# A change to a kernel

A Trainium2 kernel in raw Bass. Each change is traced through the code before it is run; then its result is given, and at the end why.

## The inputs

From the reference program:

~~~python
kernel_name = 'mk_gnn_ffn_d2_gnn_r32_13c8d6'
~~~

The reference program's inputs, by name, type and shape:

~~~text
x: float32 [3125, 256]
src: int32 [53125]
dst: int32 [53125]
edge_attr_16: float32 [53125, 16]
L0_gnn_mW1: float32 [528, 512]
L0_gnn_mb1: float32 [512]
L0_gnn_mW2: float32 [512, 256]
L0_gnn_mb2: float32 [256]
L0_gnn_uW1: float32 [512, 512]
L0_gnn_ub1: float32 [512]
L0_gnn_uW2: float32 [512, 256]
L0_gnn_ub2: float32 [256]
L0_ffn_sW1: float32 [256, 256]
L0_ffn_sb1: float32 [256]
L0_ffn_sW2: float32 [256, 128]
L0_ffn_sb2: float32 [128]
L0_ffn_sW3: float32 [128, 256]
L0_ffn_sb3: float32 [256]
L0_ffn_eW1: float32 [4, 256, 128]
L0_ffn_eb1: float32 [4, 128]
L0_ffn_eW2: float32 [4, 128, 64]
L0_ffn_eb2: float32 [4, 64]
L0_ffn_eW3: float32 [4, 64, 256]
L0_ffn_eb3: float32 [4, 256]
L0_ffn_gW: float32 [256, 4]
L0_ffn_gb: float32 [4]
L1_gnn_W_l1: float32 [256, 256]
L1_gnn_b1: float32 [256]
L1_gnn_W_r1: float32 [256, 256]
L1_gnn_W_l2: float32 [256, 256]
L1_gnn_b2: float32 [256]
L1_gnn_W_r2: float32 [256, 256]
L1_ffn_attention_mask: float32 [8, 1, 1, 128]
L1_ffn_wr: float32 [256, 1]
L1_ffn_br: float32 [1]
L1_ffn_w1: float32 [256, 1024]
L1_ffn_b1: float32 [1024]
L1_ffn_w2: float32 [1024, 256]
L1_ffn_b2: float32 [256]
~~~

## The kernel

This version passes the check below. Parts that the changes do not touch are left out, as marked.

~~~python
from contextlib import ExitStack
import concourse.bass as bass
from concourse import mybir
ALU = mybir.AluOpType
ACT = mybir.ActivationFunctionType
AX = mybir.AxisListType
F32 = mybir.dt.float32
F32R = mybir.dt.float32r
F16 = mybir.dt.float16
BF16 = mybir.dt.bfloat16
I32 = mybir.dt.int32
U32 = mybir.dt.uint32
I16 = mybir.dt.int16
P = 128
N_NODES = 3125
D = 256
KD = D // P
HID = 512
KH = HID // P
N_EDGES = 53125
EDGE_DIM = 16
NT = -(-N_NODES // P)
NPAD = NT * P
EC = -(-N_EDGES // P)
EPAD = EC * P
GROUP = 2 * P
NG = (N_EDGES + NT * (GROUP - 1)) // GROUP
NSLOT = NG * GROUP
NCOL = 2 * NG
REC = 2 + 2 * EDGE_DIM
# ... lines 31 to 35 left out
PIECES = 2 * KD + CH
# ... lines 37 to 40 left out
class Mem:
    def __init__(self, nc, ctx, prefix=""):
        self.nc, self.ctx, self.prefix, self.sems = nc, ctx, prefix, []
    def sb(self, name, shape, dt=F32):
        return self.ctx.enter_context(self.nc.sbuf_tensor(self.prefix + name, shape, dt))
    def ps(self, name, shape, dt=F32):
        return self.ctx.enter_context(self.nc.psum_tensor(self.prefix + name, shape, dt))
    def sem(self, name):
        self.sems.append(self.nc.alloc_semaphore(self.prefix + name))
        return self.sems[-1]
    def clear_sems(self):
        for sem in self.sems:
            self.nc.sync.sem_clear(sem)
            self.nc.release_semaphore(sem)
class Chain:
    def __init__(self, eng, sem):
        self.eng, self.sem, self.n = eng, sem, 0
    def link(self, ins):
        ins.then_inc(self.sem, 1)
        self.n += 1
        self.eng.wait_ge(self.sem, self.n)
# ... lines 62 to 65 left out
def load_ahead(eng, load, store, after_first=None):
# ... lines 67 to 75 left out
def wait_past(eng, sem, count):
    if not (isinstance(count, int) and count == 0):
        eng.wait_ge(sem, count)
def layer_norm_chunk(dve, done, at, x, xn, stats, small):
    for t in range(CH):
        dve.bn_stats(stats[:, t, :], x[:, t, :]).then_inc(done, 1)
    dve.wait_ge(done, at + CH)
# ... lines 83 to 86 left out
    dve.wait_ge(done, at + CH + 3)
# ... lines 88 to 90 left out
    dve.wait_ge(done, at + CH + 6)
    dve.scalar_tensor_tensor(out=var, in0=diff2, scalar=0.25, in1=var, op0=ALU.mult, op1=ALU.add).then_inc(done, 1)
    dve.wait_ge(done, at + CH + 7)
    bits = rstd.bitcast(I32)
    dve.tensor_scalar(bits, var.bitcast(I32), 1, None, ALU.logical_shift_right).then_inc(done, 1)
    dve.wait_ge(done, at + CH + 8)
    dve.tensor_scalar(bits, bits, -1.0, float(0x5F3759DF), ALU.mult, ALU.add).then_inc(done, 1)
    for n in range(NEWTON):
        first = at + CH + 9 + 4 * n
        dve.wait_ge(done, first)
        dve.tensor_tensor(diff, rstd, rstd, ALU.mult).then_inc(done, 1)
        dve.wait_ge(done, first + 1)
        dve.tensor_tensor(diff, diff, var, ALU.mult).then_inc(done, 1)
        dve.wait_ge(done, first + 2)
        dve.tensor_scalar(diff, diff, -0.5, 1.5, ALU.mult, ALU.add).then_inc(done, 1)
        dve.wait_ge(done, first + 3)
        dve.tensor_tensor(rstd, rstd, diff, ALU.mult).then_inc(done, 1)
    dve.wait_ge(done, at + CH + 9 + 4 * NEWTON)
# ... lines 109 to 136 left out
def stage_prepare(nc, C, A, S):
    with ExitStack() as ctx:
# ... lines 139 to 151 left out
        zero = m.sb("zero", [P, 1])
# ... lines 153 to 184 left out
        acc = [m.ps(f"acc{k}", [P, HID]) for k in range(2)]
# ... lines 186 to 192 left out
        s_cnt, s_sum = m.sem("s_cnt"), m.sem("s_sum")
# ... lines 194 to 197 left out
        s_lane, s_hot, s_hot_used, s_table = m.sem("s_lane"), m.sem("s_hot"), m.sem("s_hot_used"), m.sem("s_table")
        s_bkt, s_bkt_out, s_bkt_in = m.sem("s_bkt"), m.sem("s_bkt_out"), m.sem("s_bkt_in")
        s_w, s_x = m.sem("s_w"), [m.sem(f"s_x{b}") for b in range(2)]
# ... lines 201 to 207 left out
        with nc.Block() as block:
            @block.sync
            def _(sp):
# ... lines 211 to 223 left out
                for c in range(NCH):
# ... lines 225 to 231 left out
                    for t in range(CH * c, CH * c + CH):
                        sp.wait_ge(s_p, t + 1)
                        sp.dma_start(S.p[bass.ds(t * P, P), :], p_out[t % 2][:, :]).then_inc(s_pst[t % 2], 16)
                        sp.wait_ge(s_q, t + 1)
                        sp.dma_start(S.q[bass.ds(t * P, P), :], q_out[t % 2][:, :]).then_inc(s_qst[t % 2], 16)
# ... lines 237 to 242 left out
            def _(pool):
                pool.memset(fill[:, :, 0:1], -1.0).then_inc(s_fill, 1)
                pool.memset(fill[:, :, 1:2].bitcast(U32), 0).then_inc(s_fill, 1)
# ... lines 246 to 269 left out
            def _(act):
                act.wait_ge(s_attr, 16)
                for n in range(APARTS):
                    part = slice(n * (EC // APARTS), (n + 1) * (EC // APARTS))
                    act.activation(recs[:, part, 2:2 + EDGE_DIM].bitcast(F32R),
                                   attr[:, :].rearrange("p (c w) -> p c w", w=EDGE_DIM)[:, part, :],
                                   ACT.Copy).then_inc(s_high, 1)
                act.wait_ge(s_bkt, 1)
                act.dma_start(S.bucket.rearrange("(p j) -> p j", j=2), bkt_i[0:NG // 2, :]).then_inc(s_bkt_out, 16)
                act.wait_ge(s_bkt_out, 16)
                act.dma_start(C.bucket[0:1, 0, :], S.bucket.rearrange("(a k) -> a k", a=1)).then_inc(s_bkt_in, 16)
                act.wait_ge(s_bkt, 2)
                act.dma_start(S.bucket2.rearrange("(p j) -> p j", j=2), bkt_i[0:NG // 2, :]).then_inc(s_bkt_out, 16)
                act.wait_ge(s_bkt_out, 32)
                act.dma_start(C.bucket[0:1, 1, :], S.bucket2.rearrange("(a k) -> a k", a=1)).then_inc(s_bkt_in, 16)
                for c in range(NCH):
                    if c > 0:
                        act.wait_ge(s_xtst, 16 * c)
                    for k in range(KD):
                        for h in range(2):
                            n, w = halves(k, h)
                            act.wait_ge(s_tr, 4 * c + n + 1)
                            act.activation(xtc[:, k, 4 * P * h:4 * P * h + w], tr[h][:, 0:w],
                                           ACT.Copy).then_inc(s_xt, 1)
                    for t in range(CH * c, CH * c + CH):
# ... lines 295 to 297 left out
                        act.activation(p_out[t % 2][:, :], pq[0][t % 2][:, :], ACT.Copy).then_inc(s_p, 1)
                        if t >= 2:
                            act.wait_ge(s_qst[t % 2], 16 * (t // 2))
                        act.activation(q_out[t % 2][:, :], pq[1][t % 2][:, :], ACT.Copy).then_inc(s_q, 1)
                act.wait_ge(s_bkt_in, 32)
            @block.vector
            def _(dve):
# ... lines 305 to 309 left out
                for k in range(2):
# ... lines 311 to 313 left out
                    for b in range(NT):
                        dve.tensor_scalar(member[:, b, :], hi16[k][:, :], float(b), None, ALU.is_equal).then_inc(s_dve, 1)
                    step.n += NT
                    dve.wait_ge(s_dve, step.n)
                    if k == 0:
                        dve.sem_inc(s_members, 1)
# ... lines 320 to 323 left out
                    dve.tensor_tensor(cnt[:, 0:1], ends[:, 0:1], zero[:, :], ALU.add).then_inc(s_dve, 1)
# ... lines 325 to 327 left out
                    dve.sem_inc(s_cnt, 1)
# ... lines 329 to 337 left out
                    dve.wait_ge(s_sum, k + 1)
# ... lines 339 to 355 left out
                    dve.sem_inc(s_bkt, 1)
# ... lines 357 to 359 left out
                    if k == 0:
                        dve.sem_inc(s_order, 1)
# ... lines 362 to 378 left out
                def hot(g):
# ... lines 380 to 382 left out
                    dve.tensor_tensor(lane_one[g % 2][:, :, :, :], iota.to_broadcast([P, TC, 1, P]),
                                      lane[:, cols, :].rearrange("p c (a b) -> p c a b", a=1).to_broadcast([P, TC, 1, P]),
                                      ALU.is_equal).then_inc(s_lane, 1)
                    for j in range(TC):
                        dve.tensor_scalar(col_hot[b][:, j, :], C.iota_h[:, :], col[:, TC * g + j:TC * g + j + 1], None,
                                          ALU.is_equal).then_inc(s_dve, 1)
                    step.n += TC
                    dve.wait_ge(s_lane, g + 1)
                    dve.tensor_tensor(lane_hot[b][:, :, :, :], lane_one[g % 2][:, :, :, :].to_broadcast([P, TC, 2, P]),
                                      val[:, cols, :, :].to_broadcast([P, TC, 2, P]), ALU.mult).then_inc(s_hot, 1)
# ... lines 393 to 400 left out
            def _(pe):
                for k in range(2):
                    pe.wait_ge(s_cnt, k + 1)
                    pe.matmul(acc[0][:, 0:NT], C.before[:, :], cnt[:, :], start=True, stop=True)
                    pe.matmul(acc[1][:, 0:NT], C.ones[:, :], cnt[:, :], start=True, stop=True).then_inc(s_sum, 1)
# ... lines 406 to 409 left out
                def place(g):
                    b = g % TBUF
                    pe.wait_ge(s_hot, g + 1)
# ... lines 413 to 444 left out
                def piece(n):
                    c, at = divmod(n, PIECES)
# ... lines 447 to 456 left out
def stage_edge_network(nc, C, A, S):
    with ExitStack() as ctx:
        m = Mem(nc, ctx)
        GB, TB = 4, 8
        G, T = 2 * GB, 2 * TB
        NI = NG // G
# ... lines 463 to 467 left out
        wide = [m.sb(f"wide{b}", [P, 2, P]) for b in range(2)]
        hot = [m.sb(f"hot{b}", [P, 2, P]) for b in range(4)]
# ... lines 470 to 474 left out
        p_sum = [m.ps(f"p_sum{b}", [P, HID]) for b in range(2)]
        deg_g = m.sb("deg_g", [P, G])
        s_p, s_p_high, s_p_low = [m.sem(f"e_p{c}") for c in range(NCH)], m.sem("e_p_high"), m.sem("e_p_low")
        s_w, s_rec = m.sem("e_w"), [m.sem(f"e_rec{b}") for b in range(2)]
        s_gath = [m.sem(f"e_gath{b}") for b in range(TB)]
        s_init, s_agg_zero, s_prep = m.sem("e_init"), m.sem("e_agg_zero"), m.sem("e_prep")
        s_wide, s_hot, s_tr, s_trs = m.sem("e_wide"), m.sem("e_hot"), m.sem("e_tr"), m.sem("e_trs")
        s_h, s_add, s_relu, s_sum, s_acc = (
# ... lines 483 to 488 left out
        def edges(i, step):
# ... lines 490 to 492 left out
            step(NI - 1, False, True)
        with nc.Block() as block:
            @block.sync
            def _(sp):
# ... lines 497 to 506 left out
                with sp.Fori(1, NI) as i:
                    for b in range(2):
                        sp.wait_ge(s_add, T * i + TB * b - TB)
                        sp.dma_start(rb[b][:, :, :], recs_v[:, bass.ds(G * i + GB * b, GB), :]).then_inc(s_rec[b], 16)
            @block.gpsimd
            def _(pool):
                pool.memset(w_c[:, :], 0.0).then_inc(s_init, 1)
                pool.memset(C.deg_src[:, :], 0.0).then_inc(s_init, 1)
                for b in range(2):
                    pool.memset(wide[b][:, :, 64:66], 1.0).then_inc(s_init, 1)
                    pool.memset(wide[b][:, :, 66:P], 0.0).then_inc(s_init, 1)
                def gathers(i, first, last):
                    for b in range(2):
                        pool.wait_ge(s_rec[b], 16 * i + 16)
                        pool.nop(nofuse=True)
                        for r in range(TB):
                            if not (first and b == 0):
                                pool.wait_ge(s_add, T * i + TB * b - TB + r + 1)
                                pool.nop(nofuse=True)
                            at = (r % 2) * REC + 1
                            pool.indirect_dma_start(
                                qg[r][:, :], None, S.q[:, :],
                                bass.IndirectOffsetOnAxis(ap=rb[b][:, r // 2, at:at + 1].bitcast(U32), axis=0)
                            ).then_inc(s_gath[r], 16)
                edges(pool, gathers)
            @block.scalar
            def _(act):
                act.wait_ge(s_w, 96)
                act.activation(w_cat[:, :], w_c[:, :], ACT.Copy).then_inc(s_prep, 1)
                act.wait_ge(s_prep, 1)
                act.activation(w_ch[:, :], w_cat[:, :].bitcast(F32), ACT.Copy).then_inc(s_prep, 1)
                for c in range(NCH):
                    act.wait_ge(s_p[c], 16)
                    act.activation(p_hl[:, c * CH:(c + 1) * CH, 0, :], p_hl[:, c * CH:(c + 1) * CH, 1, :].bitcast(F32),
                                   ACT.Copy).then_inc(s_p_high, 1)
                act.wait_ge(s_init, 6)
                def widen(i, q):
# ... lines 544 to 546 left out
                    both = wide[q % 2][:, :, 0:64].rearrange("p j (h w) -> p j h w", h=2)
                    act.activation(both, src.rearrange("p j (a w) -> p j a w", a=1).to_broadcast([P, 2, 2, 32]),
                                   ACT.Copy).then_inc(s_wide, 1)
                def take(i, q):
                    act.wait_ge(s_tr, G * i + q + 1)
                    act.activation(trs[q % 2][:, 0:2, :], p_tr[q % 2][:, 0:2, :], ACT.Copy).then_inc(s_trs, 1)
                    act.activation(trs[q % 2][:, 2:4, :], p_tr[q % 2][:, 2:4, :], ACT.Copy,
                                   accum_out=deg_g[:, q:q + 1]).then_inc(s_trs, 1)
                def body(i, first, last):
                    if first:
                        widen(i, 0)
                        widen(i, 1)
                        take(i, 0)
                    for q in range(G):
                        if not (last and q >= G - 2):
                            widen(*ahead(i, q, 2))
                        if not (last and q == G - 1):
                            take(*ahead(i, q, 1))
                        for j in range(2):
                            t = 2 * q + j
                            act.wait_ge(s_add, T * i + t + 1)
                            act.activation(hb[t % 4][:, :], hb[t % 4][:, :], ACT.Relu).then_inc(s_relu, 1)
                edges(act, body)
            @block.vector
            def _(dve):
# ... lines 572 to 581 left out
                iota = C.iota_f[:, :].rearrange("p (a n) -> p a n", a=1)
                def one_hot(i, q):
                    b = q // GB
                    dve.wait_ge(s_rec[b], 16 * i + 16)
                    node = rb[b][:, q % GB, :].rearrange("p (j w) -> p j w", w=REC)[:, :, 0:1]
                    dve.tensor_tensor(hot[q % 4][:, :, :], iota.to_broadcast([P, 2, P]), node.to_broadcast([P, 2, P]),
                                      ALU.is_equal).then_inc(s_hot, 1)
                def accumulate(i, q, bucket):
                    dve.wait_ge(s_sum, G * i + q + 1)
                    wait_past(dve, s_acc, 2 * (G * i + q))
                    agg = C.agg[:, bass.ds(bucket, 1), :].rearrange("p a n -> p (a n)")
                    dve.tensor_tensor(agg, p_sum[q % 2][:, :], agg, ALU.add).then_inc(s_acc, 1)
                    deg = C.deg_src[:, bass.ds(bucket, 1)]
                    dve.tensor_tensor(deg, deg_g[:, q:q + 1], deg, ALU.add).then_inc(s_acc, 1)
                def body(i, first, last):
                    if first:
                        dve.wait_ge(s_init, 6)
                        dve.wait_ge(s_agg_zero, 1)
                        one_hot(i, 0)
                        one_hot(i, 1)
                    for q in range(G):
                        if q > 0 and not (first and q < 2):
                            accumulate(*behind(i, q, 2), buckets.pop(0))
                        if not (last and q >= G - 2):
                            if not (first and q < 2):
                                dve.wait_ge(s_sum, G * i + q - 1)
                            one_hot(*ahead(i, q, 2))
                        for j in range(2):
                            t = 2 * q + j
                            dve.wait_ge(s_h, T * i + t + 1)
                            dve.wait_ge(s_gath[t % TB], 16 * (2 * i + t // TB) + 16)
                            dve.tensor_tensor(hb[t % 4][:, :], p_h[t % 4][:, :], qg[t % TB][:, :],
                                              ALU.add).then_inc(s_add, 1)
                        if q == 0:
                            since = 0 if first else G * i - 2
                            count = G - 2 if first else G + 2 if last else G
                            buckets = list(load_buckets(nc, dve, C.bucket[0:1, 0, bass.ds(since, count)]))
                            if not first:
                                accumulate(i - 1, G - 2, buckets.pop(0))
                    if last:
                        for q in (G - 2, G - 1):
                            accumulate(i, q, buckets.pop(0))
                edges(dve, body)
            @block.tensor
            def _(pe):
                def transposes(i, q):
                    pe.wait_ge(s_wide, G * i + q + 1)
                    pe.wait_ge(s_hot, G * i + q + 1)
                    for j in range(2):
                        pe.transpose(p_tr[q % 2][:, j, :], wide[q % 2][:, j, :], C.ident[:, :])
                    for j in range(2):
                        last = pe.transpose(p_tr[q % 2][:, 2 + j, :], hot[q % 4][:, j, :], C.ident[:, :])
                    last.then_inc(s_tr, 1)
                def hidden(i, q, bucket, first):
                    pe.wait_ge(s_trs, 2 * (G * i + q) + 2)
                    for j in range(2):
                        t = 2 * q + j
                        if not (first and t < 4):
                            pe.wait_ge(s_add, T * i + t - 3)
                        for h in range(2):
                            pe.matmul(p_h[t % 4][:, :], trs[q % 2][:, 2 + j, :],
                                      p_hl[:, bass.ds(bucket, 1), h, :].rearrange("p a n -> p (a n)"),
# ... lines 644 to 646 left out
                def sums(i, q, first):
                    if not (first and q < 2):
                        pe.wait_ge(s_acc, 2 * (G * i + q) - 2)
                    for j in range(2):
                        t = 2 * q + j
                        pe.wait_ge(s_relu, T * i + t + 1)
                        last = pe.matmul(p_sum[q % 2][:, :], hot[q % 4][:, j, :], hb[t % 4][:, :],
                                         start=(j == 0), stop=(j == 1))
                    last.then_inc(s_sum, 1)
                def body(i, first, last):
                    if first:
                        pe.wait_ge(s_p_low, NCH)
                        pe.wait_ge(s_prep, 5)
                        transposes(i, 0)
                    for q in range(G):
                        if not (last and q == G - 1):
                            transposes(*ahead(i, q, 1))
                        if q == 0:
                            buckets = load_buckets(nc, pe, C.bucket[0:1, 0, bass.ds(G * i, G)])
                        hidden(i, q, buckets[q], first)
                        if q > 0:
                            sums(i, q - 1, first)
                        elif not first:
                            sums(i - 1, G - 1, False)
                    if last:
                        sums(i, G - 1, False)
# ... lines 673 to 678 stand in the diff
        self.full, self.empty, self.per = m.sem(f"{name}_full"), m.sem(f"{name}_empty"), per
    def to_fill(self, pe, c, g):
        n = len(self.banks)
        wait_past(pe, self.empty, self.per * c + (g - n + 1 if g >= n else 0))
        return self.banks[g % n]
    def to_take(self, eng, c, g):
        eng.wait_ge(self.full, self.per * c + g + 1)
        return self.banks[g % len(self.banks)]
HALVES = ((0, 3), (3, CH))
def transpose_chunk(pe, c, src, tr, ident, full, empty, blocks=KD):
    for k in range(blocks):
        for h, (a, b) in enumerate(HALVES):
            wait_past(pe, empty, 2 * blocks * c + (2 * k + h - 1 if k else 0))
            for t in range(a, b):
                last = pe.transpose(tr[h][:, (t - a) * P:(t - a + 1) * P], src[:, t, k * P:(k + 1) * P], ident)
            last.then_inc(full, 1)
def take_transposed(act, c, dst, tr, full, empty, blocks=KD):
    for k in range(blocks):
        for h, (a, b) in enumerate(HALVES):
            act.wait_ge(full, 2 * blocks * c + 2 * k + h + 1)
            act.activation(dst[:, k, a * P:b * P], tr[h][:, 0:(b - a) * P], ACT.Copy).then_inc(empty, 1)
def chunk(ap, c):
    return ap.rearrange("(t p) d -> p t d", p=P)[:, bass.ds(c * CH, CH), :]
def rows_on_partitions(w, p=P):
    return w.rearrange("(k p) n -> p k n", p=p)
def on_all(v):
    return v.rearrange("(a n) -> a n", a=1).to_broadcast([P, v.shape[0]])
def by_feature(v):
    return v.rearrange("(k p) -> p k", p=P)
def stage_update(nc, C, A, S):
    with ExitStack() as ctx:
# ... lines 710 to 712 left out
        deg = m.sb("deg", [P, NPAD])
        u1 = m.sb("u1", [P, KH, HID])
# ... lines 715 to 717 left out
        xT = m.sb("xT", [P, KD, CH * P])
# ... lines 719 to 725 left out
        agg = m.sb("agg_c", [P, CH, HID])
        s_agg = m.sem("u_agg")
        tr = [m.ps(f"u_tr{b}", [P, HID]) for b in range(2)]
        hidden, out = Banks(m, "u_h", 4, NA), Banks(m, "u_o", 2, NV)
        s_trf, s_tre = m.sem("u_trf"), m.sem("u_tre")
        s_w, s_zero, s_deg, s_degrow = m.sem("u_w"), m.sem("u_zero"), m.sem("u_deg"), m.sem("u_degrow")
        s_xT, s_x, s_r, s_ln = m.sem("u_xT"), m.sem("u_x"), m.sem("u_r"), m.sem("u_ln")
        s_st = m.sem("u_st")
        with nc.Block() as block:
            @block.sync
            def _(sp):
                sp.dma_start(S.deg.rearrange("(t p) -> p t", p=P), C.deg_src[:, :],
                             allow_slow_non_contiguous=True).then_inc(s_deg, 16)
                def biases():
                    sp.wait_ge(s_zero, 2)
# ... lines 741 to 743 left out
                def load(c):
                    wait_past(sp, s_trf, 2 * KH * c)
                    sp.dma_start(agg[:, :, :], C.agg[:, bass.ds(c * CH, CH), :]).then_inc(s_agg, 16)
# ... lines 747 to 750 left out
                    sp.dma_start(xT[:, :, :], S.xnT.rearrange("(k p) n -> p k n", p=P)[:, :, bass.ds(c * CH * P, CH * P)]
                                 ).then_inc(s_xT, 16)
# ... lines 753 to 759 left out
            def _(pool):
                pool.memset(b2[:, :], 0.0).then_inc(s_zero, 1)
                pool.memset(deg[:, :], 0.0).then_inc(s_zero, 1)
                pool.wait_ge(s_w, 112)
                for c in chunks(pool):
# ... lines 765 to 768 left out
                    pool.tensor_tensor(r[:, :, :], r[:, :, :], u2b[:, :, :].to_broadcast([P, CH, D]),
                                       ALU.add).then_inc(s_r, 1)
            @block.scalar
            def _(act):
# ... lines 773 to 777 left out
                for c in chunks(act):
# ... lines 779 to 781 left out
                    for k in range(KD):
                        for h, (a, b) in enumerate(HALVES):
                            g = 2 * k + h
                            src = hidden.to_take(act, c, g)
                            act.activation(msgT[:, k, a * P:b * P], src[:, 0:(b - a) * P], ACT.Copy).then_inc(hidden.empty, 1)
# ... lines 787 to 803 left out
            def _(pe):
                for c in chunks(pe):
# ... lines 806 to 810 left out
                    for k in range(KD):
                        for h, (a, b) in enumerate(HALVES):
# ... lines 813 to 816 left out
                            pe.matmul(dst, b2[:, k * P:(k + 1) * P], deg[:, bass.ds((c * CH + a) * P, (b - a) * P)],
                                      start=False, stop=True).then_inc(hidden.full, 1)
                    pe.wait_ge(s_xT, 16 * c + 16)
                    for k in range(KH):
                        for h, (a, b) in enumerate(HALVES):
                            dst = hidden.to_fill(pe, c, 2 * KD + 2 * k + h)[:, 0:(b - a) * P]
                            for j in range(KD):
                                pe.matmul(dst, u1[:, j, k * P:(k + 1) * P], xT[:, j, a * P:b * P], start=(j == 0), stop=False)
# ... lines 825 to 837 left out
def stage_experts(nc, C, A, S):
# ... lines 839 to 841 left out
    assert EH1 == P and SH2 == P and EH2 < P
    with ExitStack() as ctx:
# ... lines 844 to 852 left out
        xT = m.sb("m_xT", [P, KD, CH * P])
        h1, h2 = m.sb("h1", [P, KS, CH * P]), m.sb("h2", [P, CH * P])
        e1, e2 = m.sb("e1", [P, NE, CH * P]), m.sb("e2", [P, NE, CH * P])
        lg, ex, gt, key, first, second = (m.sb(f"g_{n}", [P, CH, NE]) for n in ("lg", "ex", "gt", "key", "first", "second"))
# ... lines 857 to 861 left out
        s_w, s_zero, s_x, s_trf, s_tre = (m.sem(f"m_{n}") for n in ("w", "zero", "x", "trf", "tre"))
# ... lines 863 to 867 left out
        with nc.Block() as block:
            @block.sync
            def _(sp):
                def weights():
# ... lines 872 to 876 left out
                    sp.wait_ge(s_zero, 2)
# ... lines 878 to 892 left out
            def _(pool):
                pool.memset(w_e3[64:P, :, :], 0.0).then_inc(s_zero, 1)
                pool.memset(e2[64:P, :, :], 0.0).then_inc(s_zero, 1)
                pool.wait_ge(s_zero, 2)
                pool.memset(e2[EH2:EH2 + 1, :, :], 1.0).then_inc(s_zero, 1)
                pool.wait_ge(s_zero, 3)
# ... lines 899 to 906 left out
            def _(act):
# ... lines 908 to 912 left out
                for c in chunks(act):
                    take_transposed(act, c, xT, tr, s_trf, s_tre)
                    if isinstance(c, int):
                        act.wait_ge(s_w, 16 * (13 + NE))
                        act.wait_ge(s_zero, 3)
# ... lines 918 to 932 left out
            def _(dve):
# ... lines 934 to 936 left out
                wide = [P, CH, NE]
                def gates(c):
                    n = [0]
                    def step(ins):
                        ins.then_inc(s_g, 1)
                        n[0] += 1
                        dve.wait_ge(s_g, GSTEPS * c + n[0])
# ... lines 944 to 950 left out
                    ins = dve.tensor_tensor(lg[:, :, :], logits, b_g[:, :, :].to_broadcast(wide), ALU.add)
                    step(ins)
                    dve.sem_inc(out.empty, 1)
                    step(dve.tensor_reduce(c1[:, :, 0], lg[:, :, :], AX.X, ALU.max))
                    dve.tensor_tensor(lg[:, :, :], lg[:, :, :], c1[:, :, :].to_broadcast(wide), ALU.subtract).then_inc(s_lg, 1)
# ... lines 956 to 958 left out
                    step(dve.tensor_tensor(gt[:, :, :], ex[:, :, :], c2[:, :, :].to_broadcast(wide), ALU.mult))
                    pick(gt, c1, first)
                    step(dve.scalar_tensor_tensor(out=gt[:, :, :], in0=first[:, :, :], scalar=-2.0, in1=gt[:, :, :],
# ... lines 962 to 968 left out
                    step(dve.tensor_tensor(first[:, :, :], first[:, :, :], c5[:, :, :].to_broadcast(wide), ALU.mult))
                    step(dve.tensor_tensor(second[:, :, :], second[:, :, :], c4[:, :, :].to_broadcast(wide), ALU.mult))
                    step(dve.tensor_tensor(gt[:, :, :], first[:, :, :], second[:, :, :], ALU.add))
                    step(dve.tensor_copy(key[:, :, :], gt[:, :, :]))
                    assert n[0] == GSTEPS, n[0]
                for c in chunks(dve):
# ... lines 975 to 978 left out
                    for t in range(CH):
                        for n in range(3):
# ... lines 981 to 992 left out
                            dve.sem_inc(out.empty, 1)
                    layer_norm_chunk(dve, s_ln, LN_STEPS * c, x2, xn2, stats, small)
            @block.tensor
            def _(pe):
                for c in chunks(pe):
# ... lines 998 to 1003 left out
                    for t in range(CH):
                        for j in range(KD):
                            last = pe.matmul(dst[:, t * NE:(t + 1) * NE], xT[:, j, t * P:(t + 1) * P], w_g[:, j, :],
                                             start=(t == 0 and j == 0), stop=(j == KD - 1), skip_group_check=True)
                    last.then_inc(out.full, 1)
                    for n, (kind, k) in enumerate(A_GROUPS):
# ... lines 1010 to 1014 left out
                        for h, (a, b) in enumerate(HALVES):
                            dst = hidden.to_fill(pe, c, 2 * n + h)[0:rows, 0:(b - a) * P]
                            if kind == "s1":
                                terms = [(w_s1[:, j, k * P:(k + 1) * P], xT[:, j, a * P:b * P]) for j in range(KD)]
                            elif kind == "e1":
                                terms = [(w_e1[:, k, j, :], xT[:, j, a * P:b * P]) for j in range(KD)]
# ... lines 1021 to 1039 left out
def stage_project(nc, C, A, S, layer):
    W_l = A.W_l1 if layer == 0 else A.W_l2
    with ExitStack() as ctx:
# ... lines 1043 to 1046 left out
        xT = m.sb("xT", [P, KD, CH * P])
        tr = [m.ps(f"tr{b}", [P, HID]) for b in range(2)]
        out = Banks(m, "o", 4, CH)
        s_w, s_x, s_trf, s_tre, s_h, s_y_st, s_xT_st = (
            m.sem(n) for n in ("w", "x", "trf", "tre", "h", "y_st", "xT_st"))
        HSTEPS = 3 + CH
        X = 16 if layer == 0 else 1
        with nc.Block() as block:
            @block.sync
            def _(sp):
# ... lines 1057 to 1062 left out
                def store(c):
                    sp.wait_ge(s_tre, 4 * c + 4)
                    sp.dma_start(S.xT.rearrange("(k p) n -> p k n", p=P)[:, :, bass.ds(c * CH * P, CH * P)],
                                 xT[:, :, :]).then_inc(s_xT_st, 16)
# ... lines 1067 to 1072 left out
            def _(act):
                for c in chunks(act):
# ... lines 1075 to 1080 left out
                    take_transposed(act, c, xT, tr, s_trf, s_tre)
            @block.vector
            def _(dve):
                def second_rows(c):
                    at = HSTEPS * c
                    dve.tensor_scalar(rdeg[:, :, :], C.nbr[:, bass.ds(c * CH, CH), D:D + 1], 1.0, None,
                                      ALU.max).then_inc(s_h, 1)
                    dve.wait_ge(s_h, at + 1)
                    dve.reciprocal(rdeg[:, :, :], rdeg[:, :, :]).then_inc(s_h, 1)
                    dve.wait_ge(s_h, at + 2)
                    wait_past(dve, s_x, c)
                    for t in range(CH):
                        tile = bass.ds(c * CH + t, 1)
                        dve.scalar_tensor_tensor(out=h[:, t, :], in0=C.nbr[:, tile, 0:D].rearrange("p a n -> p (a n)"),
                                                 scalar=rdeg[:, t, :], in1=C.z[:, tile, :].rearrange("p a n -> p (a n)"),
                                                 op0=ALU.mult, op1=ALU.add).then_inc(s_h, 1)
                    dve.wait_ge(s_h, at + 2 + CH)
                    dve.tensor_tensor(h[:, :, :], h[:, :, :], b_r[:, :, :].to_broadcast([P, CH, D]), ALU.add).then_inc(s_h, 1)
# ... lines 1099 to 1106 left out
                        products(c)
                else:
                    second_rows(0)
                    second_rows(1)
                    products(0)
                    with dve.Fori(1, NCH - 1) as c:
                        second_rows(c + 1)
                        products(c)
                    products(NCH - 1)
            @block.tensor
            def _(pe):
                pe.wait_ge(s_w, 32)
                for c in chunks(pe):
                    pe.wait_ge(s_x, X * c + X)
                    transpose_chunk(pe, c, x, tr, C.ident[:, :], s_trf, s_tre)
                    pe.wait_ge(s_tre, 4 * c + 4)
                    for t in range(CH):
                        dst = out.to_fill(pe, c, t)
                        for k in range(KD):
                            last = pe.matmul(dst[:, 0:D], xT[:, k, t * P:(t + 1) * P], w_l[:, k, :], start=(k == 0),
                                             stop=(k == KD - 1))
                        last.then_inc(out.full, 1)
        m.clear_sems()
def stage_neighbours(nc, C, A, S, layer):
# ... lines 1131 to 1250 stand in the diff
    KEEP = max(1, N_NODES // 2) - 1
    with ExitStack() as ctx:
        m = Mem(nc, ctx, "last_")
        w1, b1 = m.sb("w1", [P, KD, NHID]), m.sb("b1", [P, KF])
        w2, b2 = m.sb("w2", [P, KF, D]), m.sb("b2", [P, 1, D])
        b_r, wr, br = m.sb("b_r", [P, 1, D]), m.sb("wr", [P, D]), m.sb("br", [P, 1])
        rdeg = m.sb("rdeg", [P, NT, 1])
        xr, r, x3, y, xn = (m.sb(n, [P, CH, D]) for n in ("xr", "r", "x3", "y", "xn"))
        stats, small = m.sb("stats", [P, CH, 6]), m.sb("small", [P, 5, CH])
        row_junk = m.sb("row_junk", [P, D])
        route = m.sb("route", [P, NT])
        raw_route = m.sb("raw_route", [P, NT])
        row = m.sb("row", [P, N_NODES])
        junk, junk2 = m.sb("junk", [P, N_NODES], BF16), m.sb("junk2", [P, P])
        after = m.sb("after", [P, P])
        counts = m.sb("counts", [P, NT, 3])
        rank, gate = m.sb("rank", [P, NT]), m.sb("gate", [P, NT])
        xT = m.sb("xT", [P, KD, CH * P])
        hT = m.sb("hT", [P, KF, CH * P])
        NA = 2 * KF
        tr = [m.ps(f"tr{b}", [P, HID]) for b in range(2)]
        hidden, out = Banks(m, "h", 4, NA), Banks(m, "o", 2, CH)
        s_w, s_w_sage, s_br, s_xr, s_r, s_deg, s_x3, s_ln, s_weigh = (
            m.sem(n) for n in ("w", "w_sage", "br", "xr", "r", "deg", "x3", "ln", "weigh"))
        s_xn_st, s_xn, s_trf, s_tre, s_sum, s_b2 = (m.sem(n) for n in ("xn_st", "xn", "trf", "tre", "sum", "b2"))
        s_route, s_row, s_row_in, s_dve, s_out, s_st = (
            m.sem(n) for n in ("route", "row", "row_in", "dve", "out", "st"))
        with nc.Block() as block:
            @block.sync
            def _(sp):
# ... lines 1281 to 1301 left out
                for c in chunks(sp):
                    sp.wait_ge(s_out, CH * c + CH)
                    sp.dma_start(chunk(out_ap, c), C.nbr[:, bass.ds(c * CH, CH), 0:D]).then_inc(s_st, 16)
                sp.wait_ge(s_st, 16 * NCH)
            @block.gpsimd
            def _(pool):
                pool.wait_ge(s_w_sage, 32)
                def addends(c):
                    pool.wait_ge(s_xr, 16 * c + 16)
                    wait_past(pool, s_x3, (CH + 1) * c)
                    pool.tensor_tensor(r[:, :, :], xr[:, :, :], C.z[:, bass.ds(c * CH, CH), :], ALU.add).then_inc(s_r, 1)
                    pool.wait_ge(s_r, 2 * c + 1)
                    pool.tensor_tensor(r[:, :, :], r[:, :, :], b_r[:, :, :].to_broadcast([P, CH, D]),
                                       ALU.add).then_inc(s_r, 1)
                def residual(c):
                    pool.wait_ge(s_ln, LN_STEPS * c + LN_STEPS)
                    pool.tensor_tensor(C.z[:, bass.ds(c * CH, CH), :], x3[:, :, :], y[:, :, :], ALU.add).then_inc(s_sum, 1)
                load_ahead(pool, addends, residual)
                pool.wait_ge(s_w, 64)
                for c in chunks(pool):
                    pool.wait_ge(out.empty, CH * c + CH)
                    pool.tensor_tensor(C.nbr[:, bass.ds(c * CH, CH), 0:D], C.nbr[:, bass.ds(c * CH, CH), 0:D],
                                       b2[:, :, :].to_broadcast([P, CH, D]), ALU.add).then_inc(s_b2, 1)
            @block.scalar
            def _(act):
# ... lines 1327 to 1329 left out
                def body(c, last):
                    take_transposed(act, c, xT, tr, s_trf, s_tre)
                    if not last:
                        load_xn(c + 1)
                    for k in range(KF):
                        for h, (a, b) in enumerate(HALVES):
                            src = hidden.to_take(act, c, 2 * k + h)
                            act.activation(hT[:, k, a * P:b * P], src[:, 0:(b - a) * P], ACT.Gelu_apprx_tanh,
                                           bias=b1[:, k:k + 1]).then_inc(hidden.empty, 1)
                    for t in range(CH):
                        src = out.to_take(act, c, t)
                        act.activation(C.nbr[:, bass.ds(c * CH + t, 1), 0:D].rearrange("p a n -> p (a n)"), src[:, 0:D],
                                       ACT.Copy).then_inc(out.empty, 1)
                act.wait_ge(s_w, 64)
                load_xn(0)
                body(0, False)
                with act.Fori(1, NCH - 1) as c:
                    body(c, False)
                body(NCH - 1, True)
            @block.vector
            def _(dve):
                step = Chain(dve, s_deg)
                step.link(dve.tensor_scalar(rdeg[:, :, :], C.nbr[:, :, D:D + 1], 1.0, None, ALU.max))
                step.link(dve.reciprocal(rdeg[:, :, :], rdeg[:, :, :]))
                dve.wait_ge(s_w_sage, 32)
                for c in chunks(dve):
                    wait_past(dve, s_xn_st, 16 * c)
                    wait_past(dve, s_sum, c)
                    dve.wait_ge(s_r, 2 * c + 2)
                    for t in range(CH):
                        tile = bass.ds(c * CH + t, 1)
                        dve.scalar_tensor_tensor(out=x3[:, t, :], in0=C.nbr[:, tile, 0:D].rearrange("p a n -> p (a n)"),
# ... lines 1362 to 1364 left out
                    dve.sem_inc(s_x3, 1)
                    layer_norm_chunk(dve, s_ln, LN_STEPS * c, x3, y, stats, small)
                    dve.wait_ge(s_ln, LN_STEPS * c + LN_STEPS)
                    for t in range(CH):
                        wait_past(dve, s_weigh, CH * c + t)
                        dve.scalar_tensor_tensor(out=row_junk[:, :], in0=y[:, t, :], scalar=1.0, in1=wr[:, :],
                                                 op0=ALU.mult, op1=ALU.mult,
                                                 accum_out=raw_route[:, bass.ds(c * CH + t, 1)]).then_inc(s_weigh, 1)
# ... lines 1373 to 1376 left out
                step.link(dve.tensor_scalar(after[:, :], C.iota_f[:, :], C.part_f[:, 0:1], None, ALU.is_lt))
# ... lines 1378 to 1380 left out
                for t in range(NT):
# ... lines 1382 to 1388 left out
                    step.link(dve.scalar_tensor_tensor(out=junk2[:, 0:b - a], in0=row[:, a:b], scalar=own,
                                                       in1=after[:, 0:b - a], op0=ALU.is_equal, op1=ALU.mult,
# ... lines 1391 to 1394 left out
                for c in chunks(dve):
                    dve.wait_ge(s_b2, c + 1)
                    for t in range(CH):
                        tile = bass.ds(c * CH + t, 1)
                        rows = C.nbr[:, tile, 0:D].rearrange("p a n -> p (a n)")
# ... lines 1400 to 1403 left out
            def _(pe):
                pe.wait_ge(s_w, 64)
                for c in chunks(pe):
# ... lines 1407 to 1409 left out
                    for k in range(KF):
                        for h, (a, b) in enumerate(HALVES):
                            dst = hidden.to_fill(pe, c, 2 * k + h)[:, 0:(b - a) * P]
                            for j in range(KD):
                                last = pe.matmul(dst, w1[:, j, k * P:(k + 1) * P], xT[:, j, a * P:b * P],
# ... lines 1415 to 1422 left out
def build(nc, A, out):
    with ExitStack() as ctx:
        m = Mem(nc, ctx)
        C, S = Names(), Names()
        C.iota_i = m.sb("iota_i", [P, P], I32)
        C.iota_f = m.sb("iota_f", [P, P])
        C.iota_b = m.sb("iota_b", [P, P], F16)
        C.iota_h = m.sb("iota_h", [P, NCOL], I16)
        C.part_i = m.sb("part_i", [P, 1], I32)
        C.part_f = m.sb("part_f", [P, 1])
        C.ident = m.sb("ident", [P, P])
        C.before = m.sb("before", [P, P])
        C.ones = m.sb("ones", [P, P])
        C.zeros = m.sb("zeros", [P, P], F16)
        C.zeros_w = m.sb("zeros_w", [P, NCOL], F16)
        C.bucket = m.sb("bucket", [1, 2, NG], I32)
        C.gidx = m.sb("gidx", [P, NCOL], U32)
        C.dloc = m.sb("dloc", [P, NCOL])
        def dram(name, shape, dt=F32):
            return nc.dram_tensor(name, shape, dt).ap()
        S.recs = dram("recs_d", [NSLOT + EC, REC])
        S.bucket, S.bucket2 = dram("bucket_d", [NG], I32), dram("bucket2_d", [NG], I32)
        S.xn, S.xn1, S.xn2, S.xn3, S.x1, S.x2, S.y = (
            dram(f"{n}_d", [NPAD, D]) for n in ("xn", "xn1", "xn2", "xn3", "x1", "x2", "y"))
        S.xnT, S.xT = dram("xnT_d", [D, NPAD]), dram("xT_d", [D, NPAD])
        S.p, S.q = dram("p_d", [NPAD, HID]), dram("q_d", [NPAD, HID])
        S.deg, S.route = dram("deg_d", [NPAD]), dram("route_d", [NPAD])
# ... lines 1450 to 1460 left out
            C.nbr = e.sb("nbr", [P, NT, D + 2])
# ... lines 1462 to 1496 left out
~~~

## The check

Each version is built for the chip and then run in the instruction-level simulator with its race detector on. The run must end, and the outputs must be finite and agree with the reference within bounds. A version can fail by a data race, a semaphore race, a deadlock, NaN or inf, wrong values, a read of memory that it has not written, or a refusal by the build. The simulator fills memory that was never written with NaN and refuses most reads of bytes that still belong to an earlier tile.

## Change 1, to the kernel above

~~~diff
--- before.py
+++ after.py
@@ -673,6 +673,10 @@
                 edges(pe, body)
 def load_buckets(nc, eng, ap):
     return nc.values_load_multi_w_load_instructions(ap, engines=[eng.engine], min_val=0, max_val=NT - 1)[1]
+def load_own_buckets(nc, eng, ap):
+    return nc.values_load_multi_w_load_instructions(
+        ap, engines=[eng.engine], min_val=0, max_val=NT - 1,
+        skip_runtime_bounds_check_because="a bucket's number is counted on the chip, one less than at most NT")[1]
 class Banks:
     def __init__(self, m, name, n, per):
         self.banks = [m.ps(f"{name}{b}", [P, HID]) for b in range(n)]
@@ -1131,120 +1135,101 @@
     W_r = A.W_r1 if layer == 0 else A.W_r2
     with ExitStack() as ctx:
         m = Mem(nc, ctx, f"nbr{layer}_")
-        HB_T, HB_G = 8, 4
-        T, G = 2 * HB_T, 2 * HB_G
-        NI = NG // G
-        SUMS = 4
-        assert NT + 1 < NI - 1
+        BT = 8
+        BG = BT // 2
+        NB = NCOL // BT
+        YB, HOTS, SUMS, LOAD = 8, 4, 6, 32
         W = D + 2
-        idx = [m.sb(f"idx{b}", [P, HB_T], U32) for b in range(2)]
-        yg = [m.sb(f"yg{b}", [P, W]) for b in range(T)]
-        hot = [m.sb(f"hot{b}", [P, HB_T, P]) for b in range(2)]
-        w_r, xT = m.sb("w_r", [P, KD, D]), m.sb("xT", [P, KD, P])
+        assert NB * BT == NCOL
+        yg = [m.sb(f"yg{b}", [P, BT, W]) for b in range(YB)]
+        hot = [m.sb(f"hot{b}", [P, BT, P]) for b in range(HOTS)]
+        w_r, xT = m.sb("w_r", [P, KD, D]), m.sb("xT", [P, KD, NPAD])
         p_sum = [m.ps(f"sum{b}", [P, HID]) for b in range(SUMS)]
+        p_z = m.ps("z", [P, HID])
         p_iota = m.ps("iota", [P, 1, P])
-        p_z = m.ps("z", [P, HID])
-        s_zero, s_idx, s_hot, s_sum, s_acc = (m.sem(n) for n in ("zero", "idx", "hot", "sum", "acc"))
-        s_w, s_xT, s_z, s_z_taken, s_nbr_zero = (m.sem(n) for n in ("w", "xT", "z", "z_taken", "nbr_zero"))
-        s_gath = [m.sem(f"gath{b}") for b in range(T)]
-        def bodies(eng, step):
-            step(0, True, False, None)
-            with eng.Fori(1, NT + 1) as it:
-                step(it, False, False, it - 1)
-            with eng.Fori(NT + 1, NI - 1) as it:
-                step(it, False, False, None)
-            step(NI - 1, False, True, None)
+        s_zero, s_hot, s_sum, s_acc = (m.sem(n) for n in ("zero", "hot", "sum", "acc"))
+        s_w, s_z, s_z_taken, s_nbr_zero = (m.sem(n) for n in ("w", "z", "z_taken", "nbr_zero"))
+        s_gath = [m.sem(f"gath{b}") for b in range(YB)]
         with nc.Block() as block:
             @block.sync
             def _(sp):
                 sp.dma_start(w_r[:, :, :], rows_on_partitions(W_r)).then_inc(s_w, 16)
-                xT_v = S.xT.rearrange("(k p) n -> p k n", p=P)
-                sp.dma_start(xT[:, :, :], xT_v[:, :, 0:P]).then_inc(s_xT, 16)
-                with sp.Fori(1, NT) as t:
-                    sp.wait_ge(s_z, t)
-                    sp.dma_start(xT[:, :, :], xT_v[:, :, bass.ds(t * P, P)]).then_inc(s_xT, 16)
+                sp.dma_start(xT[:, :, :], S.xT.rearrange("(k p) n -> p k n", p=P)).then_inc(s_w, 16)
             @block.gpsimd
             def _(pool):
-                for b in range(T):
-                    pool.memset(yg[b][:, D:W], 1.0).then_inc(s_zero, 1)
-                def gathers(i, first, last, tile):
-                    for b in range(2):
-                        pool.wait_ge(s_idx, 2 * i + b + 1)
+                for b in range(YB):
+                    pool.memset(yg[b][:, :, D:W], 1.0).then_inc(s_zero, 1)
+                for n in range(NB):
+                    if n >= YB:
+                        pool.wait_ge(s_sum, BG // 2 * (n - YB) + BG // 2)
                         pool.nop(nofuse=True)
-                        for r in range(HB_T):
-                            t = HB_T * b + r
-                            if not first and r % 2 == 0:
-                                pool.wait_ge(s_sum, G * i + t // 2 - G + 1)
-                                pool.nop(nofuse=True)
-                            pool.indirect_dma_start(yg[t][:, 0:D], None, S.y[:, :],
-                                                    bass.IndirectOffsetOnAxis(ap=idx[b][:, r:r + 1], axis=0)
-                                                    ).then_inc(s_gath[t], 16)
-                bodies(pool, gathers)
+                    for j in range(BT):
+                        t = BT * n + j
+                        if t >= 2:
+                            pool.wait_ge(s_gath[(t - 2) // BT % YB], 16 * (BT * ((t - 2) // BT // YB) + (t - 2) % BT + 1))
+                            pool.nop(nofuse=True)
+                        pool.indirect_dma_start(yg[n % YB][:, j, 0:D], None, S.y[:, :],
+                                                bass.IndirectOffsetOnAxis(ap=C.gidx[:, t:t + 1], axis=0)
+                                                ).then_inc(s_gath[n % YB], 16)
             @block.scalar
             def _(act):
-                act.sem_inc(s_z_taken, 1)
-                def body(i, first, last, tile):
-                    for b in range(2):
-                        if not first:
-                            act.wait_ge(s_gath[HB_T * b + HB_T - 2], 16 * i)
-                            act.wait_ge(s_gath[HB_T * b + HB_T - 1], 16 * i)
-                        act.activation(idx[b][:, :].bitcast(F32), C.gidx[:, bass.ds(T * i + HB_T * b, HB_T)].bitcast(F32),
-                                       ACT.Copy).then_inc(s_idx, 1)
-                    if tile is not None:
-                        act.wait_ge(s_z, i)
-                        act.activation(C.z[:, bass.ds(tile, 1), :].rearrange("p a n -> p (a n)"), p_z[:, 0:D],
-                                       ACT.Copy).then_inc(s_z_taken, 1)
-                bodies(act, body)
+                for tile in range(NT):
+                    act.wait_ge(s_z, tile + 1)
+                    act.activation(C.z[:, tile, :], p_z[:, 0:D], ACT.Copy).then_inc(s_z_taken, 1)
             @block.vector
             def _(dve):
                 dloc = C.dloc[:, :].rearrange("p (c a) -> p c a", a=1)
-                wide = [P, HB_T, P]
-                def one_hot(i, b):
-                    dve.tensor_tensor(hot[b][:, :, :], p_iota[:, :, :].to_broadcast(wide),
-                                      dloc[:, bass.ds(T * i + HB_T * b, HB_T), :].to_broadcast(wide),
-                                      ALU.is_equal).then_inc(s_hot, 1)
-                def accumulate(i, q, bucket):
-                    dve.wait_ge(s_sum, G * i + q + 1)
-                    wait_past(dve, s_acc, G * i + q)
+                wide = [P, BT, P]
+                def one_hot(n):
+                    dve.tensor_tensor(hot[n % HOTS][:, :, :], p_iota[:, :, :].to_broadcast(wide),
+                                      dloc[:, BT * n:BT * n + BT, :].to_broadcast(wide), ALU.is_equal).then_inc(s_hot, 1)
+                def accumulate(g, bucket):
+                    if g % 2 == 0:
+                        dve.wait_ge(s_sum, g // 2 + 1)
+                    if g > 0:
+                        dve.wait_ge(s_acc, g)
                     nbr = C.nbr[:, bass.ds(bucket, 1), :].rearrange("p a n -> p (a n)")
-                    dve.tensor_tensor(nbr, p_sum[q % SUMS][:, 0:W], nbr, ALU.add).then_inc(s_acc, 1)
-                def body(i, first, last, tile):
-                    if first:
-                        dve.tensor_copy(p_iota[:, 0, :], C.iota_f[:, :]).then_inc(s_nbr_zero, 1)
-                        dve.memset(C.nbr[:, :, :], 0.0).then_inc(s_nbr_zero, 1)
-                        dve.wait_ge(s_nbr_zero, 2)
-                        one_hot(i, 0)
-                        one_hot(i, 1)
-                    buckets = list(load_buckets(nc, dve, C.bucket[0:1, 1, bass.ds(G * i, G)]))
-                    for b in range(2):
-                        for q in range(HB_G * b, HB_G * b + HB_G):
-                            accumulate(i, q, buckets[q])
-                        if not last:
-                            one_hot(i + 1, b)
-                bodies(dve, body)
+                    dve.tensor_tensor(nbr, p_sum[g % SUMS][:, 0:W], nbr, ALU.add).then_inc(s_acc, 1)
+                dve.tensor_copy(p_iota[:, 0, :], C.iota_f[:, :]).then_inc(s_nbr_zero, 1)
+                dve.wait_ge(s_nbr_zero, 1)
+                for n in range(HOTS - 1):
+                    one_hot(n)
+                dve.memset(C.nbr[:, :, :], 0.0).then_inc(s_nbr_zero, 1)
+                dve.wait_ge(s_nbr_zero, 2)
+                for n in range(NB):
+                    if n * BG % LOAD == 0:
+                        buckets = load_own_buckets(nc, dve, C.bucket[0:1, 1, n * BG:min(n * BG + LOAD, NG)])
+                    for q in range(BG):
+                        g = BG * n + q
+                        accumulate(g, buckets[g % LOAD])
+                        if q == 1 and n + HOTS - 1 < NB:
+                            one_hot(n + HOTS - 1)
             @block.tensor
             def _(pe):
-                pe.wait_ge(s_w, 16)
-                pe.wait_ge(s_zero, T)
-                def body(i, first, last, tile):
-                    if tile is not None:
-                        pe.wait_ge(s_xT, 16 * i)
-                        pe.wait_ge(s_z_taken, i)
-                        for k in range(KD):
-                            mm = pe.matmul(p_z[:, 0:D], xT[:, k, :], w_r[:, k, :], start=(k == 0), stop=(k == KD - 1))
-                        mm.then_inc(s_z, 1)
-                    for q in range(G):
-                        if not (first and q < SUMS):
-                            pe.wait_ge(s_acc, G * i + q - SUMS + 1)
-                        if q % HB_G == 0:
-                            pe.wait_ge(s_hot, 2 * i + q // HB_G + 1)
+                def product(tile):
+                    if tile > 0:
+                        pe.wait_ge(s_z_taken, tile)
+                    for k in range(KD):
+                        mm = pe.matmul(p_z[:, 0:D], xT[:, k, tile * P:(tile + 1) * P], w_r[:, k, :], start=(k == 0),
+                                       stop=(k == KD - 1))
+                    mm.then_inc(s_z, 1)
+                pe.wait_ge(s_w, 32)
+                pe.wait_ge(s_zero, YB)
+                for n in range(NB):
+                    if 0 < n <= NT:
+                        product(n - 1)
+                    pe.wait_ge(s_hot, n + 1)
+                    for q in range(BG):
+                        g = BG * n + q
+                        if q == 0:
+                            pe.wait_ge(s_gath[n % YB], 16 * BT * (n // YB + 1))
+                        if g >= SUMS and g % 2 == 0:
+                            pe.wait_ge(s_acc, g - SUMS + 2)
                         for j in range(2):
-                            t = 2 * q + j
-                            pe.wait_ge(s_gath[t], 16 * i + 16)
-                            last_mm = pe.matmul(p_sum[q % SUMS][:, 0:W], hot[t // HB_T][:, t % HB_T, :], yg[t][:, :],
-                                                start=(j == 0), stop=(j == 1))
-                        last_mm.then_inc(s_sum, 1)
-                bodies(pe, body)
+                            mm = pe.matmul(p_sum[g % SUMS][:, 0:W], hot[n % HOTS][:, 2 * q + j, :],
+                                           yg[n % YB][:, 2 * q + j, :], start=(j == 0), stop=(j == 1))
+                        if g % 2 == 1:
+                            mm.then_inc(s_sum, 1)
 def stage_last(nc, C, A, S, out_ap):
     NHID = A.w1.shape[1]
     KF = NHID // P
~~~

### Trace

1. The diff in order.
 - `load_own_buckets` is new and has the runtime bounds check skipped.
 - Constants: BT=8, BG=4, NB=NCOL//8, YB=8, HOTS=4, SUMS=6, LOAD=32.
 - Buffers: `yg` becomes 8 × [P,8,258], `hot` becomes 4 × [P,8,P], `xT` becomes [P,2,3200], and `idx` is gone. PSUM holds six sums, `z` and `iota`.
 - Semaphores: `s_idx` and `s_xT` are gone; there are eight `s_gath`, one per batch buffer.
 - sync: one load of all of `xT`, counted on `s_w`.
 - gpsimd: unrolled gathers straight from `C.gidx`, with a wait on gather t-2.
 - scalar: only copies of `p_z`.
 - vector: one-hots three batches ahead; sums accumulated in pairs.
 - tensor: at most one product per batch, then four sums.

2. Counts. NT=25 and NG=(53125+25*255)//256=59500//256=232, so NCOL=464 and NB=58. 58*8=464 satisfies the assert. Groups number 58*4=232=NG, so every group is visited once.

3. Space. `yg` takes 8*8*258*4=66048 bytes, `hot` 16384, `w_r` 2048, `xT` 25600: 110080 bytes. `C.nbr` is 25800 and `C.z`, if [P,25,256], 25600. The printed constants of `build` take about 10500. That is near 172000, against about 208 KiB usable. Which other tensors are alive (`C.agg` would add 51200) is in left-out lines, so the total cannot be formed. PSUM: six sums plus `z` are seven full banks and `iota` is the eighth. That fits, with no two tensors in one bank.

4. `s_w`. Two DMAs add 16 each, and PE waits only for 32, the total. Neither order matters. This covers both `w_r` and every column of `xT`.

5. Product and `p_z`. n=1 runs product(0), and n=25 runs product(24): 25 in all. ACT waits `s_z >= tile+1`; PE waits `s_z_taken >= tile` before overwriting. For tile 1, PE needs 1, given by ACT's copy of tile 0. Removing the initial `sem_inc(s_z_taken, 1)` is matched by `if tile > 0`. This alternation keeps PE and ACT apart in that bank.

6. Sums and banks. PE raises `s_sum` on odd g. DVE at g=0 waits 1, so groups 0 and 1 are complete, since matmuls complete in program order. At g=6 PE waits `s_acc >= 2`, so banks 0 and 1 are free for groups 6 and 7. At g=100 it waits 96, and groups 94 and 95 are taken. At g=230 it waits 226, covering 224 and 225. DVE's last pair waits `s_sum >= 116`, which is 232/2. Could PE stall on DVE while DVE stalls on PE? DVE's pair 0,1 needs only `s_sum` 1, issued before g=6, so there is no cycle.

7. One-hots. DVE writes 0, 1, 2 first, after `s_nbr_zero >= 1` covers the iota copy. At n=0, q=1 it writes hot[3], unused so far. At n=1 it writes hot[0], after `accumulate(4)` waited `s_sum >= 3`: groups 0 to 5 done, so batch 0 has been read. At n=54 it writes batch 57 over batch 53's buffer after `s_sum >= 109`, groups up to 217, while batch 53 ends at 215. Reuse is safe.

8. `C.nbr`. The memset is fenced by `s_nbr_zero >= 2`, and each accumulate waits `s_acc >= g`. Buckets are loaded when 4n is a multiple of 32: groups 0, 32, ..., 224, the last with 8 values. `buckets[g % LOAD]` then reaches 0..7. All values are used within their own load. Thirty-two register values at once is far above the earlier 8 or 10; register limits are not visible, and the Trainium skill does not say how many an engine has.

9. Yg reuse. At n=8 Pool waits `s_sum >= 2`, which is batch 0 complete. At n=57 it waits 100, groups up to 199, and batch 49 ends at 199. The ones columns D:W are written by the memsets only, and PE waits `s_zero >= 8`. PE's wait of 16*8*(n//8+1) is 128 for batch 0 and 1024 for batch 57. No later gather on that semaphore can be issued before batch n is consumed, so only the batch's own increments can fill that count.

10. The Pool throttle is a different kind of wait. At t=2 it is `wait_ge(s_gath[0], 16)`, meant as gather 0. Gather 1 was issued at t=1 with no wait and also adds 16 to `s_gath[0]`. Is gather 0 certain to be the one that supplies the 16? The Trainium skill's DMA page says engines finish independently, that two DMAs in flight on one semaphore can fill each other's count, and that the same queue does not order completions. So gather 1's increments, or a mix of both, can meet it. At t=3 the wait is 32 while gather 2 is in flight besides gather 1. A middle trip, t=66: value 16*(8+0+1)=144 on semaphore 0, while gather 65 adds there too. Near the end, t=463: gather 461 has index 5 of batch 57, value 16*(56+6)=992 on `s_gath[1]`, with gather 462 in flight. Only where t-1 starts a new batch, such as t=9, does t-1 use another semaphore.

11. Does anything close step 10? Data does not rest on it: PE waits for all eight gathers, and `C.gidx` is not rewritten here. Values would therefore be right. But the wait itself can be met by different increments, which is the semaphore race condition. The replaced stage gave each gather its own semaphore, and its ACT waited on both of the last two, so it never read a partial count of mixed gathers. No line orders gather t-1 after t-2 here.

12. Weighing. PE, DVE and ACT chains close. Space and registers remain unseen. The Pool wait is ambiguous from t=2, on almost every trip. The forecast is a semaphore race reported on `s_gath`; the doubt is whether the detector treats consecutive gathers of one Pool queue as ordered, in which case the version would pass.

Verdict before the run: it fails with a semaphore race (chance of passing: 42 in 100).

### Result

The version failed with a semaphore race.

~~~text
SemaphoreRace: Pool (I-9080) waits for semaphore $220 nbr0_gath0 >= 16, which can be met by Pool (I-9075) (incremented it to 16) and also by Pool (I-9078) (incremented it to 32): on hardware the wait may pass after either.
~~~

## Trying a fix

Step 10 found it: at t=2 Pool (I-9080) waits for `nbr0_gath0 >= 16`, and either gather, I-9075 or I-9078, can supply that. Gathers t-1 and t-2 need separate semaphores; splitting each buffer's by parity keeps two gathers in flight.

~~~diff
--- before.py
+++ after.py
@@ -1150,5 +1150,5 @@
         s_zero, s_hot, s_sum, s_acc = (m.sem(n) for n in ("zero", "hot", "sum", "acc"))
         s_w, s_z, s_z_taken, s_nbr_zero = (m.sem(n) for n in ("w", "z", "z_taken", "nbr_zero"))
-        s_gath = [m.sem(f"gath{b}") for b in range(YB)]
+        s_gath = [[m.sem(f"gath{b}_{k}") for k in range(2)] for b in range(YB)]
         with nc.Block() as block:
             @block.sync
@@ -1167,9 +1167,10 @@
                         t = BT * n + j
                         if t >= 2:
-                            pool.wait_ge(s_gath[(t - 2) // BT % YB], 16 * (BT * ((t - 2) // BT // YB) + (t - 2) % BT + 1))
+                            pool.wait_ge(s_gath[(t - 2) // BT % YB][t % 2],
+                                         16 * (BG * ((t - 2) // BT // YB) + (t - 2) % BT // 2 + 1))
                             pool.nop(nofuse=True)
                         pool.indirect_dma_start(yg[n % YB][:, j, 0:D], None, S.y[:, :],
                                                 bass.IndirectOffsetOnAxis(ap=C.gidx[:, t:t + 1], axis=0)
-                                                ).then_inc(s_gath[n % YB], 16)
+                                                ).then_inc(s_gath[n % YB][j % 2], 16)
             @block.scalar
             def _(act):
@@ -1223,5 +1224,6 @@
                         g = BG * n + q
                         if q == 0:
-                            pe.wait_ge(s_gath[n % YB], 16 * BT * (n // YB + 1))
+                            for k in range(2):
+                                pe.wait_ge(s_gath[n % YB][k], 16 * BG * (n // YB + 1))
                         if g >= SUMS and g % 2 == 0:
                             pe.wait_ge(s_acc, g - SUMS + 2)
~~~

Gather t shares a semaphore only with gathers Pool has already waited for, so each count has one source: 16 at t=2, 64 at t=8, 496 at t=463. PE waits for both halves, 64 for batch 0 and 512 for batch 57; reuse stays behind `s_sum`. The stage holds 24 semaphores against 26 before the change. A wrong index or a fault hidden behind the first remains the risk, a small one. Chance of passing: 88 in 100.

The patched version passed the check.

The run confirms that the parity split cures the fault at every Pool wait. Nothing ran on a chip. The patched wait names gather t-2 alone, and two gathers may still be in flight. It takes back no part of the change. The cost is sixteen gather semaphores in place of eight and two PE waits per batch. The four edits were tested only together.

## Why change 1 failed

Among DMAs that share one semaphore, an increment that a wait for at least a count did not count is safe only when it is ordered after the wait or after the increments that were counted. The Trainium skill's DMA page states that placing two DMAs on one queue does not order their completions. Before the change each slot's gather had its own semaphore in `s_gath[t]`. On a chip the wait may pass early, but it guards no data; only the limit on outstanding gathers loosens.

The trace in hindsight. Steps 10 and 11 decided it and hold: gather t-1 can fill the count meant for gather t-2, and no data rests on that wait. The patched version's pass settles, for the simulator and the build, the doubts of steps 3 and 8 about space and 32 bucket registers, and it raised no objection to the PE, DVE and ACT chains of steps 5 to 9. The closing doubt, that one Pool queue might count as ordering consecutive gathers, is settled against it by the message.

To carry over. When several DMAs share one semaphore, check each wait for a partial count: unless every DMA that it leaves out is ordered after the wait, or after the completion of the DMAs that it counts, the wait does not identify the earlier ones; a wait for the total of all that can have been issued by then does.
